# Graph layer: edge sums, normalised nodes, two-layer MLP with residual

A Trainium2 kernel in raw Bass, and a series of changes to it. Each change is traced through the code, then its result is given.

Edges are read in rounds of four chunks of 384 rows, with a short chunk at the end, and the tensor engine multiplies them with one-hot matrices to sum each chunk into a window of 32 destination nodes, which the vector engine adds into `aggT`. Nodes go in blocks of 256: the vector, gpsimd and scalar engines normalise a block of `x`, the tensor engine transposes it into `tr_ps`, and `h_out` and `rest_of_h` split it into `hT_hi` and `hT_lo`. Groups of one or two blocks then pass `layer1_h`, `layer1_agg`, `relu` and `layer2`, and `finish` adds `x` and the bias before the store. Every engine runs its own instruction stream, and counting semaphores order them. If `flag` reports a chunk outside its window, a second pass under `If` repeats the sums with one-hots 512 nodes wide.

## The inputs

The reference program's inputs, by name, type and shape:

~~~text
x: float32 [6250, 128]
src: int32 [106250]
dst: int32 [106250]
edge_attr_128: float32 [106250, 128]
L0_gnn_W1: float32 [256, 512]
L0_gnn_b1: float32 [512]
L0_gnn_W2: float32 [512, 128]
L0_gnn_b2: float32 [128]
~~~

## The kernel

This version passes the check below.

~~~python
from contextlib import ExitStack
import concourse.bass as bass
from concourse import mybir
P = 128
F32 = mybir.dt.float32
F32R = mybir.dt.float32r
I32 = mybir.dt.int32
ALU = mybir.AluOpType
ACT = mybir.ActivationFunctionType
AX_X = mybir.AxisListType.X
G = 3
CHUNK = P * G
W = 32
TILES = 4
ROUND = TILES * CHUNK
RING = 8
HOTS = 8
BLOCK = 2 * P
SLACK = 3 * CHUNK
WIDE = 512
CLEARS = 8
def graph_layer(nc, x, dst, edge_attr, W1, b1, W2, b2, out):
    N, F = x.shape
    E = edge_attr.shape[0]
    H = W1.shape[1]
    HT = H // P
    MEAN = E // N
    FULL = E // CHUNK
    REST = E - FULL * CHUNK
    GR = 7
    KREST = REST // GR
    NR = FULL // TILES
    NROUNDS = NR + 1
    NB = -(-N // BLOCK)
    NLAST = N - (NB - 1) * BLOCK
    NWIDE = -(-(N + W) // WIDE)
    CC = FULL - 2 * P
    assert F == P and H == HT * P and HT == 4 and E == MEAN * N
    assert FULL % TILES == 0 and REST == KREST * GR and 0 < KREST <= P and 0 < CC <= P
    assert NLAST % 2 == 0 and NB % 2 == 1
    def rounds_by(b):
        if b >= NB - 1:
            return NROUNDS
        need = MEAN * BLOCK * (b + 1) + SLACK
        return min(-(-need // ROUND), NR)
    for b in range(NB - 1):
        assert ROUND * rounds_by(b) - SLACK >= MEAN * BLOCK * (b + 1) or rounds_by(b) == NROUNDS
    ROUNDS = [list(range(rounds_by(b - 1) if b else 0, rounds_by(b))) for b in range(NB)]
    assert max(len(r) for r in ROUNDS) <= 4
    def chunks_of(r):
        return [FULL] if r == NR else list(range(r * TILES, (r + 1) * TILES))
    def chunks_by(b):
        return min(rounds_by(b) * TILES, FULL) + (rounds_by(b) == NROUNDS)
    def width(b):
        return NLAST // 2 if isinstance(b, int) and b == NB - 1 else P
    ONES = 3
    NS = (NB + ONES) // 2
    assert (NB - ONES) % 2 == 0
    def blocks_of(s):
        if isinstance(s, int) and s < ONES:
            return [s]
        return [s * 2 - ONES, s * 2 - ONES + 1]
    def start_of(s):
        return s * BLOCK if isinstance(s, int) and s < ONES else s * (2 * BLOCK) - ONES * BLOCK
    def group_of(b):
        return b if b < ONES else (b + ONES) // 2
    def group1(k):
        b = k - 1
        return group_of(b) if b >= 0 and blocks_of(group_of(b))[-1] == b else None
    def group2(k):
        return group1(k - 1)
    EARLY = ONES
    FLAG = 11
    assert group1(FLAG) is not None and group2(FLAG) is None
    def cols_of(s):
        return sum(2 * width(b) for b in blocks_of(s))
    def place(b):
        first = BLOCK if b >= ONES and (b - ONES) % 2 else 0
        return slice(first, first + 2 * width(b))
    with ExitStack() as ctx:
        def sb(name, shape, dt=F32):
            return ctx.enter_context(nc.sbuf_tensor(name, shape, dt))
        def sem(name):
            return ctx.enter_context(nc.semaphore(name))
        edges = sb("edges", [P, RING, TILES * G * F])
        aggT = sb("aggT", [P, NWIDE * WIDE])
        hT_hi = sb("hT_hi", [P, N], F32R)
        hT_lo = sb("hT_lo", [P, N], F32R)
        xs = sb("xs", [P, NB, 2 * F])
        onehot = sb("onehot", [P, HOTS, TILES * G, W])
        relA = sb("relA", [P, CHUNK])
        relB = sb("relB", [P, CHUNK])
        relC = sb("relC", [CC, CHUNK])
        relD = sb("relD", [1, REST])
        relT = sb("relT", [P, FULL, G])
        relT_rest = sb("relT_rest", [P, GR])
        colA = sb("colA", [P, 8])
        colB = sb("colB", [P, 8])
        colC = sb("colC", [CC, 8])
        colD = sb("colD", [1, 8])
        limit = sb("limit", [P, 3])
        base_tab = sb("base_tab", [1, NROUNDS * TILES], I32)
        over = sb("over", [1, 3])
        flag = sb("flag", [1, 1], I32)
        iota = sb("iota", [P, WIDE])
        ident = sb("ident", [P, P])
        sums = sb("sums", [P, 2, 4 * F])
        w1 = sb("w1", [P, 2, H])
        w1_hi = sb("w1_hi", [P, 2, H], F32R)
        w1_lo = sb("w1_lo", [P, 2, H], F32R)
        agg_hi = sb("agg_hi", [P, 2 * BLOCK], F32R)
        agg_lo = sb("agg_lo", [P, 2 * BLOCK], F32R)
        w2 = sb("w2", [P, HT, F])
        b1_row = sb("b1_row", [HT, P])
        b1_col = sb("b1_col", [P, HT])
        b2_all = sb("b2_all", [P, F])
        negmean = sb("negmean", [P, 2, 2])
        var = sb("var", [P, 2, 2])
        rstd = sb("rstd", [P, 2, 2])
        shift = sb("shift", [P, 2, 2])
        power = sb("power", [P, 2])
        halves = sb("halves", [P, 2, 2, 6])
        meanvar = sb("meanvar", [P, 2, 2, 2])
        xn = sb("xn", [P, 2, 2, F])
        hidden = sb("hidden", [P, HT, 2 * BLOCK])
        outrow = sb("outrow", [P, 2, 2 * F])
        early = hidden[:, :, :].rearrange("p t n -> p (t n)").bitcast(I32)
        dstA = early[:, 0:CHUNK]
        dstB = early[:, CHUNK:2 * CHUNK]
        dstC = early[0:CC, 2 * CHUNK:3 * CHUNK]
        dstD = early[0:1, 3 * CHUNK:3 * CHUNK + REST]
        iota_i = outrow[:, :, :].rearrange("p a n -> p (a n)").bitcast(I32)
        limit_i = early[:, 4 * CHUNK:4 * CHUNK + 3]
        wide_dst = w1[:, 0, 0:GR]
        wide_base = w1[:, 0, GR:GR + NWIDE]
        wide_hot = edges[:, 1:4, :].rearrange("p a b -> p (a b)")
        bank = [ctx.enter_context(nc.psum_tensor(f"bank{i}", [P, 512], F32)) for i in range(8)]
        sums_ps = bank[0]
        turn_ps = bank[1]
        tr_ps = bank[2]
        hid_ps = [bank[3], bank[4], bank[6], bank[7]]
        out_ps = bank[5]
        row_ps = bank[5]
        misc_ps = bank[7]
        dst_landed = [sem(f"dst_landed{i}") for i in range(4)]
        x_first_landed = sem("x_first_landed")
        x_next_landed = sem("x_next_landed")
        x_landed = [sem(f"x_landed{i}") for i in range(4)]
        x_last_landed = sem("x_last_landed")
        b1_landed = sem("b1_landed")
        b2_landed = sem("b2_landed")
        w1_landed = sem("w1_landed")
        w2_landed = sem("w2_landed")
        edges_landed = [sem(f"edges_landed{i}") for i in range(RING)]
        const_step = sem("const_step")
        ident_ready = sem("ident_ready")
        limit_ready = sem("limit_ready")
        iota_i_ready = sem("iota_i_ready")
        iota_ready = sem("iota_ready")
        agg_cleared = sem("agg_cleared")
        rel_ready = sem("rel_ready")
        rel_turned = sem("rel_turned")
        rel_copied = sem("rel_copied")
        bases_turned = sem("bases_turned")
        bases_ready = sem("bases_ready")
        overrun_ready = sem("overrun_ready")
        overrun_turned = sem("overrun_turned")
        flag_ready = sem("flag_ready")
        onehot_ready = sem("onehot_ready")
        round_summed = sem("round_summed")
        sums_copied = sem("sums_copied")
        sums_turned = sem("sums_turned")
        agg_added = sem("agg_added")
        halves_ready = sem("halves_ready")
        stats_ready = sem("stats_ready")
        var_ready = sem("var_ready")
        pow_ready = sem("pow_ready")
        rstd_ready = sem("rstd_ready")
        xn_ready = sem("xn_ready")
        residual_ready = sem("residual_ready")
        b1_ready = sem("b1_ready")
        w1_hi_ready = sem("w1_hi_ready")
        w1_ready = sem("w1_ready")
        agg_hi_ready = sem("agg_hi_ready")
        agg_lo_ready = sem("agg_lo_ready")
        h_turned = sem("h_turned")
        hT_hi_ready = sem("hT_hi_ready")
        hT_lo_ready = sem("hT_lo_ready")
        hidden_summed = sem("hidden_summed")
        hidden_ready = sem("hidden_ready")
        out_summed = sem("out_summed")
        out_added = sem("out_added")
        over_read = sem("over_read")
        stored_one = [sem(f"stored_one{i}") for i in range(2)]
        stored = sem("stored")
        vec_step = sem("vec_step")
        wide_rel_ready = sem("wide_rel_ready")
        wide_turned = sem("wide_turned")
        wide_copied = sem("wide_copied")
        wide_landed = sem("wide_landed")
        wide_dst_ready = sem("wide_dst_ready")
        wide_hot_ready = sem("wide_hot_ready")
        wide_summed = sem("wide_summed")
        wide_added = sem("wide_added")
        rounds_v = edge_attr[0:FULL * CHUNK, :].rearrange("(r t p g) f -> p r t (g f)", p=P, g=G, t=TILES)
        chunks_v = edge_attr[0:FULL * CHUNK, :].rearrange("(c p g) f -> p c (g f)", p=P, g=G)
        rest_v = edge_attr[FULL * CHUNK:E, :].rearrange("(p g) f -> p (g f)", g=GR)
        x_v = x[0:(NB - 1) * BLOCK, :].rearrange("(b p j) f -> p b (j f)", p=P, j=2)
        x_last_v = x[(NB - 1) * BLOCK:N, :].rearrange("(p j) f -> p (j f)", j=2)
        out_v = out[0:(NB - 1) * BLOCK, :].rearrange("(b p j) f -> p b (j f)", p=P, j=2)
        out_last_v = out[(NB - 1) * BLOCK:N, :].rearrange("(p j) f -> p (j f)", j=2)
        block = ctx.enter_context(nc.Block())
        @block.sync
        def _(sp):
            def load(r):
                if r >= RING:
                    sp.wait_ge(round_summed, r - RING + 1)
                slot = r % RING
                if r == NR:
                    sp.dma_start(edges[0:KREST, slot, 0:GR * F], rest_v).then_inc(edges_landed[slot], 16)
                else:
                    sp.dma_start(edges[:, slot, :].rearrange("p (t n) -> p t n", t=TILES),
                                 rounds_v[:, r, :, :]).then_inc(edges_landed[slot], 16)
            def load_x(b):
                if b - 3 >= 4:
                    sp.wait_ge(x_landed[b % 4], 16 * ((b - 3) // 4))
                sp.dma_start(xs[:, b, :], x_v[:, b, :]).then_inc(x_landed[b % 4], 16)
            def store(n, s):
                sp.wait_ge(out_added, n + 1)
                bs = blocks_of(s)
                if isinstance(s, int) and s == NS - 1:
                    sp.dma_start(out_v[:, bs[0], :], outrow[:, 0, :]).then_inc(stored, 16)
                    sp.dma_start(out_last_v, outrow[0:width(NB - 1), 1, :]).then_inc(stored, 16)
                elif len(bs) == 1:
                    sp.dma_start(out_v[:, s, :], outrow[:, s % 2, :]).then_inc(stored_one[s % 2] if n < NS else stored, 16)
                else:
                    sp.dma_start(out_v[:, bass.ds(bs[0], 2), :], outrow[:, :, :]).then_inc(stored, 16)
            sp.dma_start(dstA[:, :], dst[0:P * CHUNK].rearrange("(c e) -> c e", e=CHUNK)).then_inc(dst_landed[0], 16)
            load(0)
            load(1)
            sp.dma_start(w1[:, :, :], W1.rearrange("(t p) h -> p t h", p=P)).then_inc(w1_landed, 16)
            load(2)
            sp.dma_start(xs[:, 1:3, :], x_v[:, 1:3, :]).then_inc(x_next_landed, 16)
            load(3)
            load(4)
            sp.dma_start(w2[:, :, :], W2.rearrange("(t p) f -> p t f", p=P)).then_inc(w2_landed, 16)
            for r in range(5, RING):
                load(r)
            for k in range(NB):
                if 3 <= k + 3 < NB - 1:
                    load_x(k + 3)
                if k + 3 == NB - 1:
                    sp.dma_start(xs[0:NLAST // 2, NB - 1, :], x_last_v).then_inc(x_last_landed, 16)
                early = k <= EARLY + 1
                if early and group2(k - 1) is not None:
                    store(group2(k - 1), group2(k - 1))
                for r in ROUNDS[k]:
                    if r + RING < NROUNDS:
                        load(r + RING)
                if not early and group2(k - 1) is not None:
                    store(group2(k - 1), group2(k - 1))
            store(NS - 2, NS - 2)
            store(NS - 1, NS - 1)
            sp.wait_ge(stored, 16 * (NS - ONES + 1))
            sp.wait_ge(flag_ready, 1)
            again = sp.value_load(flag[0:1, 0:1], min_val=0, max_val=1)
            with sp.If(again > 0):
                with sp.Fori(0, FULL) as c:
                    sp.wait_ge(wide_summed, c * NWIDE + 1)
                    sp.dma_start(edges[:, 0:1, 0:G * F], chunks_v[:, bass.ds(c, 1), :]).then_inc(wide_landed, 16)
                sp.wait_ge(wide_summed, FULL * NWIDE + 1)
                sp.dma_start(edges[0:KREST, 0, 0:GR * F], rest_v).then_inc(wide_landed, 16)
                for s in range(ONES):
                    store(NS + s, s)
                with sp.Fori(ONES, NS - 1) as s:
                    store(NS + s, s)
                store(2 * NS - 1, NS - 1)
                sp.wait_ge(stored, 16 * (2 * NS - ONES + 2))
        @block.gpsimd
        def _(pool):
            def spread(b):
                w, par = width(b), b % 2
                pool.wait_ge(stats_ready, b + 1)
                if b >= 2:
                    pool.wait_ge(xn_ready, b - 1)
                nc.gpsimd.tensor_scalar(var[0:w, par, :], meanvar[0:w, par, :, 1], 1e-5, None,
                                        ALU.add).then_inc(var_ready, 1)
                nc.gpsimd.tensor_scalar(negmean[0:w, par, :], meanvar[0:w, par, :, 0], -1.0, None,
                                        ALU.mult).then_inc(var_ready, 1)
                pool.wait_ge(var_ready, 2 * b + 2)
                nc.gpsimd.tensor_tensor(rstd[0:w, par, :], var[0:w, par, :], power[0:w, :], ALU.pow).then_inc(pow_ready, 1)
                pool.wait_ge(pow_ready, b + 1)
                nc.gpsimd.tensor_tensor(shift[0:w, par, :], negmean[0:w, par, :], rstd[0:w, par, :],
                                        ALU.mult).then_inc(rstd_ready, 1)
            nc.gpsimd.memset(ident[:, :], 0.0).then_inc(const_step, 1)
            nc.gpsimd.iota(iota_i[:, 0:WIDE], [[1, WIDE]], base=0, channel_multiplier=0).then_inc(iota_i_ready, 1)
            for i in range(3):
                nc.gpsimd.iota(limit_i[:, i:i + 1], [[0, 1]], base=i * P * CHUNK - SLACK,
                               channel_multiplier=CHUNK).then_inc(const_step, 1)
            nc.gpsimd.memset(power[:, :], -0.5).then_inc(const_step, 1)
            pool.wait_ge(const_step, 5)
            nc.gpsimd.affine_select(out=ident[:, :], in_=ident[:, :], compare_op=ALU.not_equal, fill=1.0,
                                    base=0, pattern=[[-1, P]], channel_multiplier=1).then_inc(ident_ready, 1)
            nc.gpsimd.tensor_copy(limit[:, :], limit_i[:, :]).then_inc(limit_ready, 1)
            n = NWIDE * WIDE // CLEARS
            def clear(first, last):
                for i in range(first, last):
                    nc.gpsimd.memset(aggT[:, i * n:(i + 1) * n], 0.0).then_inc(agg_cleared, 1)
            clear(0, 1)
            pool.wait_ge(rel_ready, 1)
            clear(1, 6)
            pool.wait_ge(rel_ready, 4)
            spread(0)
            clear(6, CLEARS)
            for b in range(1, NB):
                spread(b)
        @block.scalar
        def _(act):
            act.dma_start(xs[:, 0, :], x_v[:, 0, :]).then_inc(x_first_landed, 16)
            act.dma_start(dstB[:, :], dst[P * CHUNK:2 * P * CHUNK].rearrange("(c e) -> c e", e=CHUNK)
                          ).then_inc(dst_landed[1], 16)
            act.dma_start(dstC[:, :], dst[2 * P * CHUNK:FULL * CHUNK].rearrange("(c e) -> c e", e=CHUNK)
                          ).then_inc(dst_landed[2], 16)
            act.dma_start(dstD[:, :], dst[FULL * CHUNK:E].rearrange("(a e) -> a e", a=1)).then_inc(dst_landed[3], 16)
            act.dma_start(b1_row[:, :], b1.rearrange("(t p) -> t p", p=P)).then_inc(b1_landed, 16)
            act.dma_start(b2_all[:, :], b2.partition_broadcast(P)).then_inc(b2_landed, 16)
            def normalise(b):
                w, par = width(b), b % 2
                act.wait_ge(rstd_ready, b + 1)
                if b >= 2:
                    act.wait_ge(h_turned, b - 1)
                for j in range(2):
                    ins = nc.scalar.activation(xn[0:w, par, j, :], xs[0:w, b, j * F:(j + 1) * F], ACT.Relu,
                                               bias=shift[0:w, par, j:j + 1], scale=rstd[0:w, par, j:j + 1])
                ins.then_inc(xn_ready, 1)
            def h_out(b):
                w = width(b)
                act.wait_ge(h_turned, b + 1)
                nc.scalar.activation(hT_hi[:, b * BLOCK:b * BLOCK + 2 * w], tr_ps[:, 0:2 * w],
                                     ACT.Copy).then_inc(hT_hi_ready, 1)
            def copy_sums(k):
                act.wait_ge(round_summed, rounds_by(k))
                if k >= 2:
                    act.wait_ge(sums_turned, k - 1)
                rows, n = (W, F) if k == NB - 1 else (P, len(ROUNDS[k]) * F)
                nc.scalar.activation(sums[0:rows, k % 2, 0:n], sums_ps[0:rows, 0:n], ACT.Copy).then_inc(sums_copied, 1)
            def round_agg(b, added, halves, n):
                act.wait_ge(agg_added, added)
                if not (isinstance(n, int) and n == 0):
                    act.wait_ge(hidden_summed, n * HT)
                nc.scalar.activation(agg_hi[:, halves].rearrange("f (j p) -> f j p", j=2),
                                     aggT[:, bass.ds(b * BLOCK, halves.stop - halves.start)
                                          ].rearrange("f (p j) -> f j p", j=2), ACT.Copy).then_inc(agg_hi_ready, 1)
            def relu(n, s):
                cols = cols_of(s)
                for t in range(HT):
                    act.wait_ge(hidden_summed, n * HT + t + 1)
                    if t == 0 and not (isinstance(n, int) and n == 0):
                        act.wait_ge(out_summed, n)
                    nc.scalar.activation(hidden[:, t, 0:cols], hid_ps[t][:, 0:cols], ACT.Relu,
                                         bias=b1_col[:, t:t + 1]).then_inc(hidden_ready, 1)
            act.wait_ge(iota_i_ready, 1)
            nc.scalar.activation(iota[:, :], iota_i[:, 0:WIDE], ACT.Copy).then_inc(iota_ready, 1)
            act.wait_ge(w1_landed, 16)
            nc.scalar.activation(w1_hi[:, :, :], w1[:, :, :], ACT.Copy).then_inc(w1_hi_ready, 1)
            normalise(0)
            act.wait_ge(rel_turned, 3)
            act.wait_ge(rel_copied, 5)
            nc.scalar.activation(b1_col[:, :], misc_ps[:, 96:96 + HT], ACT.Copy).then_inc(b1_ready, 1)
            h_out(0)
            copy_sums(0)
            act.wait_ge(b1_ready, 1)
            for k in range(1, NB):
                early = k <= EARLY
                if k >= 2:
                    h_out(k - 1)
                if not early:
                    copy_sums(k)
                round_agg(k - 1, chunks_by(k - 1), place(k - 1), group_of(k - 1))
                if group1(k) is not None:
                    relu(group1(k), group1(k))
                if k == 1:
                    normalise(1)
                if early:
                    copy_sums(k)
                if k + 1 < NB:
                    normalise(k + 1)
            h_out(NB - 1)
            round_agg(NB - 1, FULL + 1, place(NB - 1), NS - 1)
            relu(NS - 1, NS - 1)
            act.wait_ge(flag_ready, 1)
            again = act.value_load(flag[0:1, 0:1], min_val=0, max_val=1)
            with act.If(again > 0):
                act.wait_ge(wide_added, FULL * NWIDE + NWIDE + 1)
                def again_group(n, s):
                    act.wait_ge(stored, 16 * (n - ONES + 1))
                    for i, b in enumerate(blocks_of(s)):
                        round_agg(b, FULL + 1, slice(i * BLOCK, i * BLOCK + 2 * width(b)), n)
                    relu(n, s)
                for s in range(ONES):
                    again_group(NS + s, s)
                with act.Fori(ONES, NS - 1) as s:
                    again_group(NS + s, s)
                again_group(2 * NS - 1, NS - 1)
        @block.vector
        def _(dve):
            links = [0]
            def link(ins):
                links[0] += 1
                ins.then_inc(vec_step, 1)
                dve.wait_ge(vec_step, links[0])
            def build(r):
                if r >= HOTS:
                    dve.wait_ge(round_summed, r - HOTS + 1)
                slot = r % HOTS
                if r == NR:
                    hot, of, p = onehot[0:KREST, slot, 0:GR, :], relT_rest[0:KREST, :], KREST
                else:
                    hot, p = onehot[:, slot, :, :], P
                    of = relT[:, r * TILES:(r + 1) * TILES, :].rearrange("p c g -> p (c g)")
                n = of.shape[-1]
                nc.vector.tensor_tensor(hot, of.unsqueeze(2).to_broadcast([p, n, W]),
                                        iota[0:p, 0:W].unsqueeze(1).to_broadcast([p, n, W]),
                                        ALU.is_equal).then_inc(onehot_ready, 1)
            def stats(b):
                w, par = width(b), b % 2
                if b == 0:
                    dve.wait_ge(x_first_landed, 16)
                elif b < 3:
                    dve.wait_ge(x_next_landed, 16)
                elif b == NB - 1:
                    dve.wait_ge(x_last_landed, 16)
                else:
                    dve.wait_ge(x_landed[b % 4], 16 * ((b - 3) // 4 + 1))
                for j in range(2):
                    nc.vector.bn_stats(halves[0:w, par, j, :], xs[0:w, b, j * F:(j + 1) * F]).then_inc(halves_ready, 1)
                if b >= 2:
                    dve.wait_ge(rstd_ready, b - 1)
                dve.wait_ge(halves_ready, 2 * b + 2)
                for j in range(2):
                    ins = nc.vector.bn_aggr(meanvar[0:w, par, j, :], halves[0:w, par, j, :])
                ins.then_inc(stats_ready, 1)
            def add_b2(b):
                w = width(b)
                dve.wait_ge(xn_ready, b + 1)
                if b == 0:
                    dve.wait_ge(b2_landed, 16)
                r = xs[0:w, b, :].rearrange("p (j f) -> p j f", j=2)
                nc.vector.tensor_tensor(r, r, b2_all[0:w, :].unsqueeze(1).to_broadcast([w, 2, F]),
                                        ALU.add).then_inc(residual_ready, 1)
            def rest_of_h(b):
                w = width(b)
                dve.wait_ge(hT_hi_ready, b + 1)
                cols = slice(b * BLOCK, b * BLOCK + 2 * w)
                nc.vector.tensor_tensor(hT_lo[:, cols], tr_ps[:, 0:2 * w], hT_hi[:, cols].bitcast(F32),
                                        ALU.subtract).then_inc(hT_lo_ready, 1)
            def rest_of_agg(n, b, halves):
                dve.wait_ge(agg_hi_ready, n + 1)
                split = lambda t: t.rearrange("f (j p) -> f j p", j=2)
                nc.vector.tensor_tensor(split(agg_lo[:, halves]),
                                        aggT[:, bass.ds(b * BLOCK, halves.stop - halves.start)
                                             ].rearrange("f (p j) -> f j p", j=2),
                                        split(agg_hi[:, halves].bitcast(F32)), ALU.subtract).then_inc(agg_lo_ready, 1)
            def finish(n, s):
                bs = blocks_of(s)
                dve.wait_ge(out_summed, n + 1)
                if isinstance(n, int):
                    dve.wait_ge(residual_ready, min(bs[-1] + 1, NB))
                    if len(bs) == 1 and 2 <= n < ONES:
                        dve.wait_ge(stored_one[n % 2], 16 * (n // 2))
                    if n == ONES:
                        dve.wait_ge(stored_one[0], 16 * ((ONES + 1) // 2))
                        dve.wait_ge(stored_one[1], 16 * (ONES // 2))
                    if ONES < n < NS:
                        dve.wait_ge(stored, 16 * (n - ONES))
                if isinstance(s, int) and s == NS - 1:
                    for i, b in enumerate(bs):
                        w = width(b)
                        ins = nc.vector.tensor_tensor(outrow[0:w, i, :], out_ps[0:w, i * 2 * F:(i + 1) * 2 * F],
                                                      xs[0:w, b, :], ALU.add)
                elif len(bs) == 1:
                    ins = nc.vector.tensor_tensor(outrow[:, s % 2, :], out_ps[:, 0:2 * F], xs[:, s, :], ALU.add)
                else:
                    ins = nc.vector.tensor_tensor(outrow[:, :, :], out_ps[:, :].rearrange("p (b f) -> p b f", b=2),
                                                  xs[:, bass.ds(bs[0], 2), :], ALU.add)
                ins.then_inc(out_added, 1)
            def load_bases(k):
                first, last = (chunks_by(k - 1) if k else 0), chunks_by(k)
                _, bases = nc.values_load_multi_w_load_instructions(
                    base_tab[0:1, first:last], engines=[dve.engine], min_val=0, max_val=N - 1,
                    skip_runtime_bounds_check_because="clamped when written")
                return bases
            def add_sums(k, bases):
                first, last = (chunks_by(k - 1) if k else 0), chunks_by(k)
                dve.wait_ge(sums_turned, k + 1)
                if k:
                    dve.wait_ge(agg_added, first)
                order = list(range(first, last, 2)) + list(range(first + 1, last, 2))
                for n, c in enumerate(order):
                    if c == first + 1:
                        dve.wait_ge(agg_added, first + n)
                    win = aggT[:, bass.ds(bases[c - first], W)]
                    at = (c - first) * W
                    nc.vector.tensor_tensor(win, turn_ps[:, at:at + W], win, ALU.add).then_inc(agg_added, 1)
            def relative(i, d, col, rel):
                dve.wait_ge(dst_landed[i], 16)
                link(nc.vector.tensor_copy(col[:, 0:1], d[:, 0:1]))
                nc.vector.tensor_scalar(rel[:, :], d[:, :], col[:, 0:1], None, ALU.subtract).then_inc(rel_ready, 1)
            def turned_ab(i, done, first=0, last=P):
                nc.vector.tensor_copy(
                    relT[:, i * P + first:i * P + last, :].rearrange("p c g -> p g c"),
                    hid_ps[i][:, 0:G * P].rearrange("p (g c) -> p g c", c=P)[:, :, first:last]).then_inc(done, 1)
            def turned_cd(done):
                nc.vector.tensor_copy(relT[:, 2 * P:FULL, :].rearrange("p c g -> p g c"),
                                      misc_ps[:, 0:G * CC].rearrange("p (g c) -> p g c", c=CC)).then_inc(done, 1)
                nc.vector.tensor_copy(relT_rest[0:KREST, :], misc_ps[0:KREST, 64:64 + GR]).then_inc(done, 1)
            def overrun(col, rel, lim):
                link(nc.vector.tensor_reduce(col[:, 1:2], rel[:, :], AX_X, ALU.max))
                link(nc.vector.tensor_reduce(col[:, 2:3], rel[:, :], AX_X, ALU.min))
                if lim is None:
                    link(nc.vector.tensor_scalar(col[:, 3:4], col[:, 0:1], float(-MEAN), float(FULL * CHUNK - SLACK),
                                                 ALU.mult, ALU.add))
                else:
                    link(nc.vector.scalar_tensor_tensor(col[:, 3:4], col[:, 0:1], float(-MEAN), lim, ALU.mult, ALU.add))
                link(nc.vector.scalar_tensor_tensor(col[:, 4:5], col[:, 2:3], -1.0, col[:, 3:4], ALU.mult, ALU.max))
                nc.vector.scalar_tensor_tensor(col[:, 5:6], col[:, 1:2], float(-(W - 1)), col[:, 4:5], ALU.add,
                                               ALU.max).then_inc(overrun_ready, 1)
            relative(0, dstA, colA, relA)
            dve.wait_ge(rel_turned, 1)
            turned_ab(0, rel_copied, 0, 4 * TILES)
            dve.wait_ge(rel_copied, 1)
            dve.wait_ge(iota_ready, 1)
            for r in ROUNDS[0]:
                build(r)
            turned_ab(0, rel_copied, 4 * TILES, P)
            relative(1, dstB, colB, relB)
            relative(2, dstC, colC, relC)
            relative(3, dstD, colD, relD)
            dve.wait_ge(bases_turned, 1)
            nc.vector.tensor_scalar(base_tab[:, 0:P], row_ps[0:1, 0:P], 0.0, float(N - 1), ALU.max,
                                    ALU.min).then_inc(bases_ready, 1)
            stats(0)
            dve.wait_ge(w1_hi_ready, 1)
            nc.vector.tensor_tensor(w1_lo[:, :, :], w1[:, :, :], w1_hi[:, :, :].bitcast(F32),
                                    ALU.subtract).then_inc(w1_ready, 1)
            dve.wait_ge(rel_turned, 2)
            turned_ab(1, rel_copied)
            dve.wait_ge(rel_turned, 3)
            turned_cd(rel_copied)
            dve.wait_ge(bases_turned, 2)
            nc.vector.tensor_scalar(base_tab[:, P:FULL], row_ps[0:1, P:FULL], 0.0, float(N - 1), ALU.max,
                                    ALU.min).then_inc(bases_ready, 1)
            nc.vector.tensor_scalar(base_tab[:, FULL:FULL + 1], colD[:, 0:1], 0.0, float(N - 1), ALU.max,
                                    ALU.min).then_inc(bases_ready, 1)
            rest_of_h(0)
            dve.wait_ge(rel_copied, 5)
            build(ROUNDS[1][0])
            stats(1)
            dve.wait_ge(bases_ready, 3)
            bases = load_bases(0)
            for k in range(1, NB):
                if k >= 2:
                    rest_of_h(k - 1)
                if k == 1:
                    dve.wait_ge(agg_cleared, CLEARS)
                add_sums(k - 1, bases)
                if k == 1:
                    for r in ROUNDS[1][1:]:
                        build(r)
                rest_of_agg(k - 1, k - 1, place(k - 1))
                if k + 1 < NB:
                    for r in ROUNDS[k + 1]:
                        build(r)
                    stats(k + 1)
                add_b2(k - 1)
                if k == 6:
                    dve.wait_ge(limit_ready, 1)
                    overrun(colA, relA, limit[:, 0:1])
                if k == 7:
                    overrun(colB, relB, limit[:, 1:2])
                if k == 8:
                    overrun(colC, relC, limit[0:CC, 2:3])
                    overrun(colD, relD, None)
                if k == 9:
                    apart = w1[0:1, 0, 0:FULL - 1]
                    link(nc.vector.tensor_tensor(apart, base_tab[:, 2:FULL + 1], base_tab[:, 0:FULL - 1],
                                                 ALU.subtract))
                    link(nc.vector.tensor_reduce(over[:, 2:3], apart, AX_X, ALU.min))
                    link(nc.vector.tensor_scalar(over[:, 2:3], over[:, 2:3], -1.0, float(W), ALU.mult, ALU.add))
                if k == FLAG:
                    dve.wait_ge(overrun_turned, 1)
                    nc.vector.tensor_reduce(over[:, 0:1], row_ps[0:1, 0:FULL], AX_X, ALU.max).then_inc(over_read, 1)
                    dve.wait_ge(overrun_ready, 4)
                    link(nc.vector.tensor_copy(over[:, 1:2], colD[:, 5:6]))
                    dve.wait_ge(over_read, 1)
                    link(nc.vector.tensor_reduce(colD[:, 6:7], over[:, :], AX_X, ALU.max))
                    nc.vector.tensor_scalar(flag[:, :], colD[:, 6:7], 0.0, None, ALU.is_gt).then_inc(flag_ready, 1)
                bases = load_bases(k)
                if group2(k) is not None:
                    finish(group2(k), group2(k))
            rest_of_h(NB - 1)
            add_sums(NB - 1, bases)
            rest_of_agg(NB - 1, NB - 1, place(NB - 1))
            add_b2(NB - 1)
            finish(NS - 1, NS - 1)
            dve.wait_ge(flag_ready, 1)
            again = dve.value_load(flag[0:1, 0:1], min_val=0, max_val=1)
            with dve.If(again > 0):
                dve.wait_ge(round_summed, NROUNDS)
                for col, rel in ((colA, relA), (colB, relB), (colC, relC), (colD, relD)):
                    nc.vector.tensor_scalar(rel[:, :], rel[:, :], col[:, 0:1], None, ALU.add).then_inc(wide_rel_ready, 1)
                for j in range(NWIDE):
                    nc.vector.memset(wide_base[:, j:j + 1], float(j * WIDE)).then_inc(wide_rel_ready, 1)
                dve.wait_ge(agg_hi_ready, NB)
                nc.vector.memset(aggT[:, :], 0.0).then_inc(wide_added, 1)
                dve.wait_ge(wide_turned, 1)
                turned_ab(0, wide_copied)
                turned_ab(1, wide_copied)
                turned_cd(wide_copied)
                dve.wait_ge(wide_copied, 4)
                dve.wait_ge(wide_rel_ready, 4 + NWIDE)
                def wide(c, of, p, g):
                    with dve.Fori(0, NWIDE) as j:
                        n = c * NWIDE + j
                        dve.wait_ge(wide_added, n + 1)
                        nc.vector.tensor_scalar(wide_dst[0:p, 0:g], of, wide_base[0:p, bass.ds(j, 1)], None,
                                                ALU.subtract).then_inc(wide_dst_ready, 1)
                        dve.wait_ge(wide_dst_ready, n + 1)
                        dve.wait_ge(wide_summed, n + 1)
                        nc.vector.tensor_tensor(wide_hot[0:p, 0:g * WIDE].rearrange("p (g w) -> p g w", w=WIDE),
                                                wide_dst[0:p, 0:g].unsqueeze(2).to_broadcast([p, g, WIDE]),
                                                iota[0:p, :].unsqueeze(1).to_broadcast([p, g, WIDE]),
                                                ALU.is_equal).then_inc(wide_hot_ready, 1)
                        dve.wait_ge(wide_summed, n + 2)
                        win = aggT[:, bass.ds(j * WIDE, WIDE)]
                        nc.vector.tensor_tensor(win, sums_ps[:, :], win, ALU.add).then_inc(wide_added, 1)
                with dve.Fori(0, FULL) as c:
                    wide(c, relT[:, bass.ds(c, 1), :].rearrange("p c g -> p (c g)"), P, G)
                wide(FULL, relT_rest[0:KREST, :], KREST, GR)
                def again_group(n, s):
                    for i, b in enumerate(blocks_of(s)):
                        rest_of_agg(NB + b, b, slice(i * BLOCK, i * BLOCK + 2 * width(b)))
                    finish(n, s)
                for s in range(ONES):
                    again_group(NS + s, s)
                with dve.Fori(ONES, NS - 1) as s:
                    again_group(NS + s, s)
                again_group(2 * NS - 1, NS - 1)
        @block.tensor
        def _(pe):
            def turn_ab(i, rel):
                for g in range(G):
                    ins = nc.tensor.transpose(hid_ps[i][:, g * P:(g + 1) * P], rel[:, g:CHUNK:G], ident[:, :])
                return ins
            def turn_cd():
                for g in range(G):
                    nc.tensor.transpose(misc_ps[:, g * CC:(g + 1) * CC], relC[:, g:CHUNK:G], ident[0:CC, 0:CC])
                for g in range(GR):
                    ins = nc.tensor.transpose(misc_ps[0:KREST, 64 + g:65 + g], relD[0:1, g:REST:GR], ident[0:1, 0:1])
                return ins
            def turn_column_a(i):
                return nc.tensor.transpose(row_ps[0:1, 0:P], colA[:, i:i + 1], ident[:, :])
            def turn_columns_bc(i):
                nc.tensor.transpose(row_ps[0:1, P:2 * P], colB[:, i:i + 1], ident[:, :])
                return nc.tensor.transpose(row_ps[0:1, 2 * P:FULL], colC[:, i:i + 1], ident[0:CC, 0:CC])
            def sum_rounds(k, first=0, last=4):
                if k >= 1 and first == 0:
                    pe.wait_ge(sums_copied, k)
                for i, r in list(enumerate(ROUNDS[k]))[first:last]:
                    slot, hots = r % RING, r % HOTS
                    cols = slice(i * F, (i + 1) * F)
                    pe.wait_ge(edges_landed[slot], 16 * (r // RING + 1))
                    pe.wait_ge(onehot_ready, r + 1)
                    if r == NR:
                        for g in range(GR):
                            ins = nc.tensor.matmul(sums_ps[0:W, cols], onehot[0:KREST, hots, g, :],
                                                   edges[0:KREST, slot, g * F:(g + 1) * F], start=(g == 0),
                                                   stop=(g == GR - 1))
                    else:
                        for g in range(G):
                            for t in range(TILES):
                                e = t * G + g
                                ins = nc.tensor.matmul(sums_ps[t * W:(t + 1) * W, cols], onehot[:, hots, e, :],
                                                       edges[:, slot, e * F:(e + 1) * F], start=(g == 0),
                                                       stop=(g == G - 1))
                    ins.then_inc(round_summed, 1)
            def turn_sums(k):
                pe.wait_ge(sums_copied, k + 1)
                if k >= 1:
                    pe.wait_ge(agg_added, chunks_by(k - 1))
                rows = W if k == NB - 1 else P
                for i in range(len(ROUNDS[k])):
                    ins = nc.tensor.transpose(turn_ps[:, i * F:i * F + rows], sums[0:rows, k % 2, i * F:(i + 1) * F],
                                              ident[0:rows, 0:rows])
                ins.then_inc(sums_turned, 1)
            def turn_x(b):
                w, par = width(b), b % 2
                pe.wait_ge(xn_ready, b + 1)
                if b >= 1:
                    pe.wait_ge(hT_lo_ready, b)
                for j in range(2):
                    ins = nc.tensor.transpose(tr_ps[:, j * w:(j + 1) * w], xn[0:w, par, j, :], ident[0:w, 0:w])
                ins.then_inc(h_turned, 1)
            def layer1_h(n, s):
                cols = cols_of(s)
                here = bass.ds(start_of(s), cols)
                if not (isinstance(n, int) and n == 0):
                    pe.wait_ge(hidden_ready, n * HT)
                if isinstance(n, int) and n < NS:
                    pe.wait_ge(hT_lo_ready, blocks_of(s)[-1] + 1)
                for t in range(HT):
                    to = slice(t * P, (t + 1) * P)
                    products = ((w1_hi, hT_hi), (w1_hi, hT_lo), (w1_lo, hT_hi))
                    for i, (wt, v) in enumerate(products):
                        nc.tensor.matmul(hid_ps[t][:, 0:cols], wt[:, 1, to], v[:, here], start=(i == 0), stop=False)
            def layer1_agg(n, s, done):
                cols = cols_of(s)
                pe.wait_ge(agg_lo_ready, done)
                for t in range(HT):
                    to = slice(t * P, (t + 1) * P)
                    products = ((w1_hi, agg_hi), (w1_hi, agg_lo), (w1_lo, agg_hi))
                    for i, (wt, v) in enumerate(products):
                        ins = nc.tensor.matmul(hid_ps[t][:, 0:cols], wt[:, 0, to], v[:, 0:cols], start=False, stop=(i == 2))
                    ins.then_inc(hidden_summed, 1)
            def layer2(n, s):
                if not (isinstance(n, int) and n == 0):
                    pe.wait_ge(out_added, n)
                pe.wait_ge(hidden_ready, n * HT + HT)
                at = 0
                for i, b in enumerate(blocks_of(s)):
                    w = width(b)
                    for j in range(2):
                        for t in range(HT):
                            ins = nc.tensor.matmul(out_ps[0:w, (2 * i + j) * F:(2 * i + j + 1) * F],
                                                   hidden[:, t, at:at + w], w2[:, t, :], start=(t == 0), stop=(t == HT - 1))
                        at += w
                ins.then_inc(out_summed, 1)
            pe.wait_ge(ident_ready, 1)
            pe.wait_ge(rel_ready, 1)
            turn_ab(0, relA).then_inc(rel_turned, 1)
            turn_column_a(0).then_inc(bases_turned, 1)
            sum_rounds(0, 0, 2)
            pe.wait_ge(rel_ready, 2)
            turn_ab(1, relB).then_inc(rel_turned, 1)
            pe.wait_ge(rel_ready, 4)
            pe.wait_ge(b1_landed, 16)
            nc.tensor.transpose(misc_ps[:, 96:96 + HT], b1_row[:, :], ident[0:HT, 0:HT])
            turn_cd().then_inc(rel_turned, 1)
            pe.wait_ge(bases_ready, 1)
            turn_columns_bc(0).then_inc(bases_turned, 1)
            sum_rounds(0, 2, 3)
            turn_x(0)
            sum_rounds(0, 3, 4)
            turn_sums(0)
            for k in range(1, NB):
                one, two = group1(k), group2(k)
                if k == 1:
                    pe.wait_ge(w1_ready, 1)
                    pe.wait_ge(rel_copied, 5)
                    pe.wait_ge(b1_ready, 1)
                if k == 2:
                    pe.wait_ge(w2_landed, 16)
                    pe.wait_ge(bases_ready, 2)
                if k == FLAG + 1:
                    pe.wait_ge(over_read, 1)
                if k <= EARLY:
                    sum_rounds(k, 0, 1)
                    if two is not None:
                        layer2(two, two)
                        sum_rounds(k, 1, 2)
                    layer1_h(one, one)
                    layer1_agg(one, one, blocks_of(one)[-1] + 1)
                    sum_rounds(k, 1 if two is None else 2, 4)
                    turn_x(k)
                    turn_sums(k)
                else:
                    sum_rounds(k)
                    if two is not None:
                        layer2(two, two)
                    if one is not None:
                        layer1_h(one, one)
                    turn_x(k)
                    turn_sums(k)
                    if one is not None:
                        layer1_agg(one, one, blocks_of(one)[-1] + 1)
                if k == FLAG:
                    pe.wait_ge(overrun_ready, 4)
                    pe.wait_ge(out_added, group1(FLAG))
                    turn_column_a(5)
                    turn_columns_bc(5).then_inc(overrun_turned, 1)
            layer1_h(NS - 1, NS - 1)
            layer1_agg(NS - 1, NS - 1, NB)
            layer2(NS - 1, NS - 1)
            pe.wait_ge(flag_ready, 1)
            again = pe.value_load(flag[0:1, 0:1], min_val=0, max_val=1)
            with pe.If(again > 0):
                pe.wait_ge(wide_rel_ready, 4)
                pe.wait_ge(out_added, NS)
                turn_ab(0, relA)
                turn_ab(1, relB)
                turn_cd().then_inc(wide_turned, 1)
                pe.wait_ge(wide_copied, 4)
                nc.tensor.transpose(row_ps[0:1, 0:P], colA[:, 0:1], ident[:, :]).then_inc(wide_summed, 1)
                def wide(c, kp, gs):
                    with pe.Fori(0, NWIDE) as j:
                        n = c * NWIDE + j
                        pe.wait_ge(wide_landed, 16 * (c + 1))
                        pe.wait_ge(wide_hot_ready, n + 1)
                        for g in range(gs):
                            ins = nc.tensor.matmul(sums_ps[:, :], edges[0:kp, 0, g * F:(g + 1) * F],
                                                   wide_hot[0:kp, g * WIDE:(g + 1) * WIDE], start=(g == 0),
                                                   stop=(g == gs - 1))
                        ins.then_inc(wide_summed, 1)
                with pe.Fori(0, FULL) as c:
                    wide(c, P, G)
                wide(FULL, KREST, GR)
                def again_group(n, s):
                    layer1_h(n, s)
                    layer1_agg(n, s, NB + blocks_of(s)[-1] + 1)
                    layer2(n, s)
                for s in range(ONES):
                    again_group(NS + s, s)
                with pe.Fori(ONES, NS - 1) as s:
                    again_group(NS + s, s)
                again_group(2 * NS - 1, NS - 1)
_INS = ["x", "dst", "edge_attr_128", "L0_gnn_W1", "L0_gnn_b1", "L0_gnn_W2", "L0_gnn_b2"]
def kernel(**inputs):
    import numpy as _np
    import concourse.bacc as _bacc
    from concourse import mybir as _mybir
    from concourse.bass_utils import run_bass_kernel_spmd as _run
    nc = _bacc.Bacc("TRN2", target_bir_lowering=False, num_devices=1)
    arrays, args = {}, []
    for name in _INS:
        a = _np.ascontiguousarray(inputs[name])
        arrays[f"in_{name}"] = a
        args.append(nc.dram_tensor(f"in_{name}", a.shape, _mybir.dt.from_np(a.dtype), kind="ExternalInput").ap())
    out = nc.dram_tensor("out_rows", inputs["x"].shape, F32, kind="ExternalOutput").ap()
    graph_layer(nc, *args, out)
    r = _run(nc, [arrays], core_ids=[0])
    return r.results[0]["out_rows"]
~~~

## The check

Each version is built for the chip and then run in the instruction-level simulator with its race detector on. The run must end, and the outputs must be finite and agree with the reference within bounds. A version can fail by a data race (a PSUM bank conflict among them), a semaphore race, a deadlock, NaN or inf, wrong values, a read of memory that it has not written, or a refusal by the build. The simulator fills memory that was never written with NaN and refuses most reads of bytes that still belong to an earlier tile.

## Change 1, to the kernel above

~~~diff
--- before.py
+++ after.py
@@ -260,10 +260,10 @@
                 if not early and group2(k - 1) is not None:
                     store(group2(k - 1), group2(k - 1))
             store(NS - 2, NS - 2)
+            sp.wait_ge(flag_ready, 1)
+            again = sp.value_load(flag[0:1, 0:1], min_val=0, max_val=1)
             store(NS - 1, NS - 1)
             sp.wait_ge(stored, 16 * (NS - ONES + 1))
-            sp.wait_ge(flag_ready, 1)
-            again = sp.value_load(flag[0:1, 0:1], min_val=0, max_val=1)
             with sp.If(again > 0):
                 with sp.Fori(0, FULL) as c:
                     sp.wait_ge(wide_summed, c * NWIDE + 1)
@@ -372,10 +372,14 @@
             act.wait_ge(b1_ready, 1)
             for k in range(1, NB):
                 early = k <= EARLY
-                if k >= 2:
+                if 2 <= k <= EARLY + 1:
                     h_out(k - 1)
+                if k >= EARLY + 2:
+                    h_out(k)
                 if not early:
                     copy_sums(k)
+                if k == EARLY + 1:
+                    h_out(k)
                 round_agg(k - 1, chunks_by(k - 1), place(k - 1), group_of(k - 1))
                 if group1(k) is not None:
                     relu(group1(k), group1(k))
~~~

The change reads `flag` before the last first-pass store and, from `k == EARLY + 1` on, has the scalar engine issue `h_out(k)` within iteration `k`. Two things are to be checked: whether `turn_x(k)` can be reached without anything the scalar engine issues after `h_out(k)`, and whether every `h_out` write of `hT_hi` is ordered against the reads in `rest_of_h` and `layer1_h`.

In the tensor engine's later iterations `turn_x(k)` stands behind `sum_rounds(k)`, `layer2` and `layer1_h`. These need `sums_copied` at `k`, a `relu` of iteration `k - 1` or `k - 2`, `xn_ready` at `k + 1` and `hT_lo_ready` at `k`, all fed by scalar instructions ahead of `h_out(k)`. `turn_sums(k)`, which needs `copy_sums(k)`, comes after, so `h_out(k)` gets its count. `flag_ready` comes from iteration `FLAG` and needs no last store.

Blocks 0 to 3 are written as in the kernel, and the loop now issues `h_out(k)` for `k` from 4 to `NB - 1`. The line `h_out(NB - 1)` behind the loop is still there, so the last columns of `hT_hi` are written twice. The second write's `h_turned` count is already met. Between the two, the scalar engine waits only in `copy_sums` and `round_agg`; the `agg_added` count stands behind `rest_of_h(NB - 2)` and covers writes through `h_out(NB - 2)`.

Nothing orders the two writes. `rest_of_h(NB - 1)` also races with the second one, but the vector engine still has `rest_of_agg`, `add_b2` and `finish` before it, so the double write is met first.

Verdict: it fails with a data race.

Result: the version failed with a data race.

~~~text
RaceCondition: Single-core race (core 0)
WRITE(hT_hi) without proper synchronization with prior op WRITE(hT_hi) which is Activation instruction #183, but this WRITE is only synchronized with Activation instructions through #182.
Prior Instruction I-956 : ACT Activation wait:S[h_turned]>=25 out=[dt.float32r@hT_hi_set+6144:[[6250, 128], [1, 106]]] in=[dt.float32@bank2_set:[[512, 128], [1, 106]], 0, 1, 0] func=ActivationFunctionType.Copy  update:S[hT_hi_ready]++1
Current Instruction I-964 : ACT Activation wait:S[h_turned]>=25 out=[dt.float32r@hT_hi_set+6144:[[6250, 128], [1, 106]]] in=[dt.float32@bank2_set:[[512, 128], [1, 106]], 0, 1, 0] func=ActivationFunctionType.Copy  update:S[hT_hi_ready]++1
~~~

## Change 2, to the kernel above

~~~diff
--- before.py
+++ after.py
@@ -215,6 +215,8 @@
             def load(r):
                 if r >= RING:
                     sp.wait_ge(round_summed, r - RING + 1)
+                elif r >= 2:
+                    sp.wait_ge(edges_landed[r - 2], 16)
                 slot = r % RING
                 if r == NR:
                     sp.dma_start(edges[0:KREST, slot, 0:GR * F], rest_v).then_inc(edges_landed[slot], 16)
@@ -372,10 +374,14 @@
             act.wait_ge(b1_ready, 1)
             for k in range(1, NB):
                 early = k <= EARLY
-                if k >= 2:
+                if 2 <= k <= EARLY + 1:
                     h_out(k - 1)
+                if k >= EARLY + 2:
+                    h_out(k)
                 if not early:
                     copy_sums(k)
+                if k == EARLY + 1:
+                    h_out(k)
                 round_agg(k - 1, chunks_by(k - 1), place(k - 1), group_of(k - 1))
                 if group1(k) is not None:
                     relu(group1(k), group1(k))
@@ -383,9 +389,11 @@
                     normalise(1)
                 if early:
                     copy_sums(k)
-                if k + 1 < NB:
                     normalise(k + 1)
-            h_out(NB - 1)
+                if k == EARLY:
+                    normalise(k + 2)
+                if not early and k + 2 < NB:
+                    normalise(k + 2)
             round_agg(NB - 1, FULL + 1, place(NB - 1), NS - 1)
             relu(NS - 1, NS - 1)
             act.wait_ge(flag_ready, 1)
@@ -556,14 +564,17 @@
             dve.wait_ge(rel_copied, 5)
             build(ROUNDS[1][0])
             stats(1)
+            stats(2)
             dve.wait_ge(bases_ready, 3)
             bases = load_bases(0)
             for k in range(1, NB):
-                if k >= 2:
+                if 2 <= k <= EARLY + 1:
                     rest_of_h(k - 1)
                 if k == 1:
                     dve.wait_ge(agg_cleared, CLEARS)
                 add_sums(k - 1, bases)
+                if k >= EARLY + 1:
+                    rest_of_h(k)
                 if k == 1:
                     for r in ROUNDS[1][1:]:
                         build(r)
@@ -571,7 +582,8 @@
                 if k + 1 < NB:
                     for r in ROUNDS[k + 1]:
                         build(r)
-                    stats(k + 1)
+                if k + 2 < NB:
+                    stats(k + 2)
                 add_b2(k - 1)
                 if k == 6:
                     dve.wait_ge(limit_ready, 1)
@@ -598,7 +610,6 @@
                 bases = load_bases(k)
                 if group2(k) is not None:
                     finish(group2(k), group2(k))
-            rest_of_h(NB - 1)
             add_sums(NB - 1, bases)
             rest_of_agg(NB - 1, NB - 1, place(NB - 1))
             add_b2(NB - 1)
@@ -775,12 +786,15 @@
                     turn_sums(k)
                 else:
                     sum_rounds(k)
+                    if k == EARLY + 1:
+                        turn_x(k)
                     if two is not None:
                         layer2(two, two)
                     if one is not None:
                         layer1_h(one, one)
-                    turn_x(k)
                     turn_sums(k)
+                    if k + 1 < NB:
+                        turn_x(k + 1)
                     if one is not None:
                         layer1_agg(one, one, blocks_of(one)[-1] + 1)
                 if k == FLAG:
~~~

The change spaces the first edge loads by `edges_landed[r - 2]` and moves `stats`, `normalise`, `turn_x`, `h_out` and `rest_of_h` about one block earlier. Two things are to be checked: whether the two slots of `meanvar` and `xn` are free when `stats(k + 2)` and `normalise(k + 2)` write them, and whether `turn_x(k + 1)` overwrites `tr_ps` only after `rest_of_h(k)`, with every wait in the new order satisfiable.

`stats(k + 2)` writes `meanvar` slot `k % 2` behind `dve.wait_ge(rstd_ready, b - 1)`, a count of `k + 1`. That increment ends `spread(k)`, which has read the slot. `stats(2)` before the loop needs count 1, from `spread(0)`, which stands behind `rel_ready` at 4 and waits for `stats(0)`, both fed by earlier vector instructions. `normalise(k + 2)` waits for `h_turned` at `k + 1`, the increment of `turn_x(k)`, the reader of that `xn` slot. Both slots are free when written.

`turn_x(k + 1)` waits for `hT_lo_ready` at `k + 1`, raised by `rest_of_h(k)`, which itself waited for `h_out(k)`; both readers of `tr_ps` are done. From `k` = 5, `h_out(k)` needs `turn_x(k)` of tensor iteration `k - 1`, and that needs `copy_sums(k - 1)`, `h_out(k - 1)` and `rest_of_h(k - 1)` of iteration `k - 1` and `normalise(k)` of iteration `k - 2`. At `k` = 4, `turn_x(4)` follows `sum_rounds(4)`, and `normalise(4)` was issued in iteration 3. `normalise(k + 2)` needs `stats(k + 2)`, which waits behind `round_agg(k - 1)`, earlier in the same scalar iteration. `edges_landed[r - 2]` belongs to a transfer already issued. Every wait points backwards.

Verdict: it passes the check.

Result: the version passed the check.

## Change 3, on top of change 2

~~~diff
--- before.py
+++ after.py
@@ -786,15 +786,12 @@
                     turn_sums(k)
                 else:
                     sum_rounds(k)
-                    if k == EARLY + 1:
-                        turn_x(k)
                     if two is not None:
                         layer2(two, two)
                     if one is not None:
                         layer1_h(one, one)
+                    turn_x(k)
                     turn_sums(k)
-                    if k + 1 < NB:
-                        turn_x(k + 1)
                     if one is not None:
                         layer1_agg(one, one, blocks_of(one)[-1] + 1)
                 if k == FLAG:
~~~

The change puts one `turn_x(k)` back between `layer1_h` and `turn_sums(k)` in the later iterations, while the other engines keep their earlier order. Two things are to be checked: whether the tensor engine reaches `turn_x(k)` without needing `copy_sums(k)` or anything else behind `h_out(k)`, and whether `normalise(k + 2)` writes its `xn` slot only after `turn_x(k)` has read it.

Ahead of `turn_x(k)` the tensor engine has `sum_rounds(k)`, `layer2(two, two)` and `layer1_h(one, one)`. They need `sums_copied` at `k` from `copy_sums(k - 1)`, `hidden_ready` from a `relu` of iteration `k - 1` (`layer2`) or `k - 2` (`layer1_h`), and one-hots built in vector iteration `k - 1` behind `round_agg(k - 2)`. `turn_x(k)` itself needs `xn_ready` at `k + 1`, from `normalise(k)`, issued in scalar iteration `k - 2` (iteration 3 for block 4), and `hT_lo_ready` at `k`, from `rest_of_h(k - 1)`. That one needs `h_out(k - 1)`, issued in iteration `k - 1`, or first in iteration 4 for block 3. `turn_sums(k)`, which needs `copy_sums(k)`, stands behind `turn_x(k)`, so `h_out(k)` receives its count.

`normalise(k + 2)` and `turn_x(k)` share `xn` slot `k % 2`. With `b` = `k + 2`, `act.wait_ge(h_turned, b - 1)` asks for `k + 1`. Each block is turned once, in order, and the increment sits on the second transpose; the TensorE page of the Trainium skill has matmuls complete in program order. `normalise(5)` in iteration 3 asks for 4, from `turn_x(3)` of tensor iteration 3. Each slot has been read before it is rewritten.

Verdict: it passes the check.

Result: the version passed the check.
